# A change to a kernel

A Trainium2 kernel in raw Bass. Each change is traced through the code before it is run; then its result is given, and at the end why.

## The inputs

From the reference program:

~~~python
kernel_name = 'mk_xattn_ffn_d1_seqx_r4_2ba1f2'
~~~

The reference program's inputs, by name, type and shape:

~~~text
x: float32 [8, 512, 256]
ctx_1024: float32 [8, 64, 256]
L0_ffn_w1: float32 [1024, 256]
L0_ffn_b1: float32 [1024]
L0_ffn_w2: float32 [256, 1024]
L0_ffn_b2: float32 [256]
~~~

## The kernel

This version passes the check below. Parts that the changes do not touch are left out, as marked.

~~~python
import math
import concourse.bass as bass
from concourse import mybir
from contextlib import ExitStack
BIG = 1e30
B, T, D = 8, 512, 256
I = 64
HID = 1024
P = 128
W = 64
CH = T // W
HR = I // 2
SLOTS = HR + CH
TW = 32
NC = T // TW
NQ = P // TW
NU = 2 * NC
EW = 2 * TW + 1
KH = D // P
EPS = 1e-5
LOADS = 4
CL = NC // LOADS
UL = 2 * CL
NG = NU // 4
QUADS = T // P
CQ = CH // QUADS
QUAD_ORDER = (1, 2, 0, 3)
PIECE_AT = (30, 20, 10, 2, 0)
TURNS_FIRST = 3
INNER = PIECE_AT.index(2)
SHIFTS = (128.0, 255.0, 127.0, 31.75, 2032.0, -1.0, 1.0, EPS, 1.984375)
NH = HID // P
OT = D // P
ACT_ONE, W_ONE = 16.0, 64.0
WARM = (10, 7, 2)
QMAX, QMIN = 127.0, -128.0
def align_ffn_kernel(nc: bass.Bass, x, ctx_in, w1, b1, w2, b2, out):
    f32, bf16, i16 = mybir.dt.float32, mybir.dt.bfloat16, mybir.dt.int16
    ALU, ACT = mybir.AluOpType, mybir.ActivationFunctionType
    tiles_in = x.rearrange("b (c p) d -> p b c d", p=P)
    tiles_out = out.rearrange("b (c p) d -> p b c d", p=P)
    ctx_v = ctx_in.rearrange("(q h) i d -> (h i) q d", h=2)
    with ExitStack() as ctx:
        def sb(name, shape, dt=f32):
            return ctx.enter_context(nc.sbuf_tensor(name, shape, dt))
        def bank(name, shape, dt=f32):
            return ctx.enter_context(nc.psum_tensor(name, shape, dt))
        def sem(name):
            return ctx.enter_context(nc.semaphore(name))
        X = sb("X", [P, NU, D])
        XT = sb("XT", [P, 2, UL, KH, P])
# ... lines 52 to 66 left out
        S = sb("S", [P, NQ, D])
# ... lines 68 to 76 left out
        ST = sb("ST", [P, NQ, KH, 2, I])
        aa = sb("aa", [P, 2, I])
        E = sb("E", [P, SLOTS, EW])
        Dm = sb("Dm", [P, SLOTS, W + 1])
        M = sb("M", [P, SLOTS, W + 1])
        R = sb("R", [P, SLOTS + 1, W + 1])
        carry = sb("carry", [P, SLOTS + 1])
        init0 = sb("init0", [P, 1])
        NL = sb("NL", [P, SLOTS, W + 1], bf16)
        A = sb("A", [P, SLOTS, W], bf16)
        code = sb("code", [P, SLOTS, W], bf16)
        Y = sb("Y", [P, SLOTS, W + 1], bf16)
# ... lines 89 to 128 left out
        ident = sb("ident", [P, P])
# ... lines 130 to 138 left out
        w1T = sb("w1T", [P, KH, HID], bf16)
# ... lines 140 to 150 left out
        PB = R[:, :, :].rearrange("p s w -> p (s w)").bitcast(bf16)[:, 0:NG * 4 * P].rearrange(
            "p (g t w) -> p g t w", g=NG, t=4)
        stats2 = sb("stats2", [P, NU, 6])
        mv2 = sb("mv2", [P, NU, 2])
        std2 = sb("std2", [P, NU])
        rstd2 = sb("rstd2", [P, NU])
        var_scaled = sb("var_scaled", [P, NU])
        xq_both = Dm[:, :, :].rearrange("p s w -> p (s w)")[:, 0:4 * D * 2]
        xq_int = xq_both[:, 0:4 * D].bitcast(i16).rearrange("p (a t d) -> p a t d", a=2, t=4)
# ... lines 160 to 163 left out
        early = h_int[:, :, :, :].rearrange("p a n t -> p (a n t)").bitcast(f32)
# ... lines 165 to 170 left out
        res = E[:, :, :].rearrange("p s u -> p (s u)")[:, 0:8 * D].rearrange("p (a t d) -> p a t d", a=2, t=4)
        bank01 = [bank("h0", [P, 512]), bank("h1", [P, 512])]
        bank23 = [bank("e0", [P, 2, D]), bank("e1", [P, 2, D])]
        bank4 = bank("t4", [P, 2, 4 * P], bf16)
        bank5 = bank("t5", [P, 512])
        bank67 = [bank("y0", [P, 2, D]), bank("y1", [P, 2, D])]
        turn5 = bank5[:, :].bitcast(bf16)
        flat4 = bank4[:, :, :].rearrange("p a b -> p (a b)")
        hidden_banks = [bank01[0], bank01[1], bank5]
        turn_banks = [bank01[0], bank01[1], flat4.bitcast(f32), bank5]
        x_in = [[sem(f"x_in{k}{a}") for a in range(2)] for k in range(LOADS)]
        ctx_loaded = sem("ctx_loaded")
        w_loaded = sem("w_loaded")
        masks_made = sem("masks_made")
        shifts_made = sem("shifts_made")
        length_order = sem("length_order")
        cells_early = sem("cells_early")
        cells_squared = sem("cells_squared")
        w_shift = sem("w_shift")
# ... lines 190 to 203 left out
        prods_made = sem("prods_made")
# ... lines 205 to 210 left out
        dve_order = sem("dve_order")
        parts_ready = sem("parts_ready")
        spread_done = sem("spread_done")
        sum_copied = sem("sum_copied")
        lanes_made = sem("lanes_made")
        ctx_centred = sem("ctx_centred")
        ctx_len_ready = sem("ctx_len_ready")
        step_done = sem("step_done")
        back_done = sem("back_done")
        cells_done = sem("cells_done")
        x1_ready = sem("x1_ready")
        var2_ready = sem("var2_ready")
        tokens_quantised = sem("tokens_quantised")
        hq_ready = sem("hq_ready")
        res_ready = sem("res_ready")
        std_ready = sem("std_ready")
        ctxT_copied = sem("ctxT_copied")
        aa_copied = sem("aa_copied")
        xT_copied = sem("xT_copied")
        rooted = sem("rooted")
        w_rounded = sem("w_rounded")
# ... lines 232 to 240 left out
        aligned = sem("aligned")
# ... lines 242 to 244 left out
        def tile_of(k, b):
            return B * QUAD_ORDER.index(k) + b
        def quad_of(g):
            return QUAD_ORDER[g // 2]
        def batch_of(g, t):
            return 4 * (g % 2) + t
        dist_banks = [bank23[0], bank23[1], bank67[0], bank67[1]]
        def spread_bank(k):
            bank_of = dist_banks[LOADS - 1 if k < LOADS - 1 else 0]
            return bank_of[:, :, :].rearrange("p a b -> p (a b)")[:, UL * k:UL * k + UL]
        path_dram = [nc.dram_tensor(f"path_dram{e}", (P, SLOTS, W), bf16) for e in range(2)]
        def store_path(queue, p, e):
            lo, hi = PIECE_AT[p], PIECE_AT[p - 1] if p else SLOTS
            flags, at = (A, lo) if e == 0 else (flags_rev, SLOTS - hi)
            queue.dma_start(path_dram[e].ap()[:, at:at + hi - lo, :], flags[:, at:at + hi - lo, :]).then_inc(path_out[p], 16)
        def load_path(queue, k, h, e, cc):
            c = CQ * QUAD_ORDER[k] + cc
            row, slot = (CH * h + c, c) if e == 0 else (2 * CH + CH * h + CH - 1 - c, c + 1)
            src = bass.AP(path_dram[e], (row * SLOTS + slot) * W, [[W, HR], [TW * SLOTS * W, NQ], [1, W]])
            at = I * h + HR * e
            dst = PB[at:at + HR, 2 * k:2 * k + 2, :, :].rearrange("i g t w -> i (g t) w")[:, h:8:2, W * cc:W * cc + W]
            queue.dma_start(dst, src).then_inc(path_in[k], 16)
        def back_count(lo):
            return 2 + 4 * (SLOTS - lo) + max(0, SLOTS - max(lo, HR))
        def load_x(queue, k, a):
            queue.dma_start(X[:, tile_of(k, B // 2 * a):tile_of(k, B // 2 * a) + B // 2, :],
                            tiles_in[:, B // 2 * a:B // 2 * a + B // 2, k, :]).then_inc(x_in[k][a], 16)
        def hidden_index(g, n):
            return NH * (g + 1) + n if g else n
        def clips_of(g):
            return (NH // 2) * (g + 2)
        block = ctx.enter_context(nc.Block())
        @block.sync
        def _(sp):
            sp.dma_start(S[:, :, :], ctx_v).then_inc(ctx_loaded, 16)
            for k in range(LOADS):
                for a in range(2):
                    load_x(sp, k, a)
            sp.wait_ge(dot_done, LOADS)
            sp.dma_start(w1_raw[:, :, :], w1.rearrange("(p n) d -> p n d", n=NH)).then_inc(w_loaded, 16)
            sp.dma_start(w2_raw[:, :, :], w2.rearrange("(n p) d -> p n d", p=P)).then_inc(w_loaded, 16)
# ... lines 286 to 310 left out
            for t in range(4):
                sp.wait_ge(res_ready, 4 * g + t + 1)
                sp.dma_start(tiles_out[:, batch_of(g, t), quad_of(g), :], res[:, g % 2, t, :]).then_inc(last_stored, 16)
            sp.wait_ge(last_stored, 64)
            for a in range(2):
# ... lines 316 to 318 left out
        def _(pool):
            nc.gpsimd.memset(ident[:, :], 0.0).then_inc(ident_made, 1)
            pool.wait_ge(ident_made, 1)
            nc.gpsimd.affine_select(out=ident[:, :], in_=ident[:, :], compare_op=ALU.not_equal, fill=1.0, base=0,
# ... lines 323 to 364 left out
            def spread_of(k):
                us = slice(UL * k, UL * k + UL)
                pool.wait_ge(moments_made, UL * (k + 1))
                nc.gpsimd.tensor_tensor(mean_gap[:, us], stats[:, us, 1], stats[:, us, 4],
                                        ALU.subtract).then_inc(spread_order, 1)
                nc.gpsimd.tensor_tensor(half_sums[:, us], stats[:, us, 2], stats[:, us, 5],
                                        ALU.add).then_inc(spread_order, 1)
                pool.wait_ge(spread_order, 5 * k + 1)
                nc.gpsimd.tensor_scalar(gap_scaled[:, us], mean_gap[:, us], math.sqrt(D) / 2, 0.0, ALU.mult,
                                        ALU.add).then_inc(spread_order, 1)
                pool.wait_ge(spread_order, 5 * k + 3)
                nc.gpsimd.tensor_tensor(gap_square[:, us], gap_scaled[:, us], gap_scaled[:, us],
                                        ALU.mult).then_inc(spread_order, 1)
                pool.wait_ge(spread_order, 5 * k + 4)
                nc.gpsimd.tensor_tensor(centred_sum[:, us], gap_square[:, us], half_sums[:, us],
                                        ALU.add).then_inc(spread_order, 1)
                pool.wait_ge(spread_order, 5 * k + 5)
                if k == 0:
                    pool.wait_ge(lanes_made, 2)
                nc.gpsimd.tensor_tensor(spread_parts[:, k, :, :], centred_sum[:, us].unsqueeze(2).to_broadcast([P, B, NQ]),
                                        quarter[:, :].unsqueeze(1).to_broadcast([P, B, NQ]), ALU.mult).then_inc(parts_ready, 1)
            def token_lengths(k):
                us = slice(UL * k, UL * k + UL)
                pool.wait_ge(rstd_ready, k + 1)
                pool.wait_ge(sum_copied, k + 1)
                nc.gpsimd.tensor_tensor(bb_part[:, us], spread_sum[:, us], rstd[:, us], ALU.mult).then_inc(length_order, 1)
                pool.wait_ge(length_order, 2 * k + 1)
# ... lines 392 to 395 left out
                if k >= 2:
                    pool.wait_ge(prods_made, 4 * (k - 1))
                nc.gpsimd.tensor_tensor(
                    lengths[:, k % 2, :, :].rearrange("p (h c) i -> p h c i", h=2),
                    aa[:, :, :].unsqueeze(2).to_broadcast([P, 2, CL, I]),
                    bb[:, us].rearrange("p (h c) -> p h c", h=2).unsqueeze(3).to_broadcast([P, 2, CL, I]),
                    ALU.add).then_inc(lengths_made, 1)
            pool.wait_ge(ctx_split, 1)
            nc.gpsimd.tensor_tensor(S_r1[:, :, :], S[:, :, :], S_hi[:, :, :], ALU.subtract).then_inc(ctx_rest, 1)
# ... lines 405 to 410 left out
            for g in range(NG - 1):
                for h in range(2):
                    pool.wait_ge(res_ready, 4 * g + 2 * h + 2)
                    b = batch_of(g, 2 * h)
                    nc.gpsimd.dma_start(tiles_out[:, b:b + 2, quad_of(g), :], res[:, g % 2, 2 * h:2 * h + 2, :],
                                        accum_op=ALU.add).then_inc(out_stored[g % 2][h], 16)
        @block.scalar
        def _(act):
            def roots(k):
                halves = (norms[:, k, :, 0:HR], mirrored[:, k, :, :])
                for e in range(2):
                    act.wait_ge(prods_made, 4 * k + 3 + e)
                    nc.scalar.activation(halves[e], halves[e], ACT.Relu).then_inc(clamped, 1)
                if k == 1:
# ... lines 425 to 431 left out
            def spread(k):
                act.wait_ge(spread_done, k + 1)
                if k == 0:
                    act.wait_ge(shifts_made, len(SHIFTS))
                eps_at = SHIFTS.index(EPS)
                nc.scalar.activation(std[:, UL * k:UL * k + UL], spread_bank(k), ACT.Sqrt, bias=shifts[:, eps_at:eps_at + 1],
                                     scale=1.0 / D).then_inc(std_ready, 1)
                nc.scalar.activation(spread_sum[:, UL * k:UL * k + UL], spread_bank(k), ACT.Copy).then_inc(sum_copied, 1)
            act.wait_ge(ident_made, 2)
            nc.scalar.activation(table_in[:, :], ident[:, 0:1], ACT.Sqrt).then_inc(table_ready, 1)
            def copy_xT(k, j):
                n = k * (UL // 2) + j
                act.wait_ge(xT_done, n + 1)
                if k >= 2 and j == 0:
                    act.wait_ge(dot_done, k - 1)
                nc.scalar.activation(XT[:, k % 2, 2 * j:2 * j + 2, :, :].rearrange("p u k n -> p (u k n)"),
                                     turn_banks[n % 4][:, :], ACT.Copy).then_inc(xT_copied, 1)
            act.wait_ge(ctx_loaded, 16)
            nc.scalar.activation(S_hi[:, :, :], S[:, :, :], ACT.Copy).then_inc(ctx_split, 1)
            act.wait_ge(ctx_mean, 1)
            for q in range(NQ):
# ... lines 453 to 456 left out
            for b in range(2):
                act.wait_ge(ctxT_done, b + 1)
                src = bank67[b][:, :, :].rearrange("p j d -> p (j d)").rearrange("p (m i) -> p m i", i=I)
                for e in range(2):
                    rows = src[:, :, 0:HR] if e == 0 else src[:, :, I - 1:HR - 1:-1]
                    nc.scalar.activation(ST[:, 2 * b:2 * b + 2, :, :, HR * e:HR * e + HR].rearrange("p q k h i -> p (q k h) i"),
                                         rows, ACT.Copy).then_inc(ctxT_copied, 1)
            act.wait_ge(aa_done, 1)
            src = bank5[:, 0:P].rearrange("p (h i) -> p h i", h=2)
            nc.scalar.activation(aa[:, :, 0:HR], src[:, :, 0:HR], ACT.Copy).then_inc(aa_copied, 1)
            nc.scalar.activation(aa[:, :, HR:I], src[:, :, I - 1:HR - 1:-1], ACT.Copy).then_inc(aa_copied, 1)
            for j in range(TURNS_FIRST, UL // 2):
                copy_xT(0, j)
# ... lines 470 to 481 left out
            act.wait_ge(ctx_rest, 1)
            nc.scalar.activation(S_mid[:, :, :], S_r1[:, :, :], ACT.Copy).then_inc(ctx_split, 1)
            act.wait_ge(w_loaded, 64)
            nc.scalar.activation(w_int[:, 0, :], w1_raw[:, :, :].rearrange("p n d -> p (n d)"), ACT.Copy,
                                 scale=W_ONE).then_inc(w_rounded, 1)
            nc.scalar.activation(w_int[:, 1, :], w2_raw[:, :, :].rearrange("p n d -> p (n d)"), ACT.Copy,
                                 scale=W_ONE).then_inc(w_rounded, 1)
            nc.scalar.activation(b1_int[:, :], b1_raw[:, :], ACT.Copy, scale=W_ONE).then_inc(w_rounded, 1)
            nc.scalar.activation(b2_int[:, :], b2_raw[:, :], ACT.Copy, scale=W_ONE).then_inc(w_rounded, 1)
            w_parts = [t.rearrange("p a b -> p (a b)") for t in (w1_q, w2_q)]
            act.wait_ge(shifts_made, len(SHIFTS))
            act.wait_ge(w_rounded, 4)
            for half, part in enumerate(w_parts):
                nc.scalar.activation(part, w_int[:, half, :], ACT.Relu, bias=shifts[:, 0:1]).then_inc(w_shift, 1)
            nc.scalar.activation(b1_q[:, :], b1_int[:, :], ACT.Relu, bias=shifts[:, 0:1]).then_inc(b_shift, 1)
            nc.scalar.activation(b2_q[:, :], b2_int[:, :], ACT.Relu, bias=shifts[:, 0:1]).then_inc(b_shift, 1)
            for half, part in enumerate(w_parts):
                act.wait_ge(w_shift, half + 1)
                nc.scalar.activation(part, part, ACT.Relu, bias=shifts[:, 1:2], scale=-1.0).then_inc(w_clip, 1)
            act.wait_ge(b_shift, 2)
            nc.scalar.activation(b1_q[:, :], b1_q[:, :], ACT.Relu, bias=shifts[:, 1:2], scale=-1.0).then_inc(b_shift, 1)
# ... lines 503 to 519 left out
                    m = n - NH // 2
                    dst = w2T[:, 2 * m:2 * m + 2, :].rearrange("p m n -> p (m n)")
                nc.scalar.activation(dst, src, ACT.Identity, bias=shifts[:, 2:3], scale=-1.0).then_inc(wT_copied, 1)
            def deviation(g):
                act.wait_ge(var2_ready, g + 2)
                nc.scalar.activation(std2[:, 4 * g:4 * g + 4], var_scaled[:, 4 * g:4 * g + 4], ACT.Sqrt).then_inc(std2_ready, 1)
            def deviation_half(j):
                act.wait_ge(var2_ready, j + 1)
                nc.scalar.activation(std2[:, 2 * j:2 * j + 2], var_scaled[:, 2 * j:2 * j + 2], ACT.Sqrt).then_inc(std2_ready, 1)
            def copy_half(j):
                act.wait_ge(xqT_done, j + 1)
                half = slice(2 * P * j, 2 * P * j + 2 * P)
                nc.scalar.activation(xqT[:, 0, :, half], bank4[:, :, half], ACT.Copy).then_inc(xqT_copied, 1)
            def round_half(j, n):
                i = NH * j + n
                act.wait_ge(h_done, i + 1)
                nc.scalar.activation(h_int[:, 0, n, 2 * P * j:2 * P * j + 2 * P], hidden_banks[i % 3][:, 0:2 * P], ACT.Identity,
                                     bias=b1_s[:, n:n + 1], scale=1.0 / W_ONE).then_inc(h_rounded, 1)
            def copy_xqT(g, k):
                if k == 0:
                    act.wait_ge(xqT_done, g + 2)
                    if g >= 2:
                        act.wait_ge(h_done, hidden_index(g - 1, 0))
                nc.scalar.activation(xqT[:, g % 2, k, :], bank4[:, k, :], ACT.Copy).then_inc(xqT_copied, 1)
            def round_hidden(g, n):
                i = hidden_index(g, n)
                act.wait_ge(h_done, i + 1)
                if g >= 2 and n == 0:
                    act.wait_ge(hq_ready, clips_of(g - 2))
                nc.scalar.activation(h_int[:, g % 2, n, :], hidden_banks[i % 3][:, :], ACT.Identity, bias=b1_s[:, n:n + 1],
                                     scale=1.0 / W_ONE).then_inc(h_rounded, 1)
# ... lines 551 to 561 left out
            act.wait_ge(cells_done, 4)
            store_path(act, INNER + 1, 1)
            for p in range(INNER + 1):
                act.wait_ge(path_out[p], 32)
            for k in range(2):
                for e in range(2):
                    for cc in range(CQ):
                        load_path(act, k, 1, e, cc)
            act.wait_ge(b_clip, 2)
            deviation_half(0)
            copy_half(0)
            deviation_half(1)
            for n in range(NH):
                round_half(0, n)
                if n == 4:
                    copy_half(1)
            for n in range(NH):
                round_half(1, n)
                if n == 3:
                    deviation(1)
            for m in range(2):
# ... lines 583 to 592 left out
        def _(v):
            own = [0]
            def link(ins):
                own[0] += 1
                ins.then_inc(dve_order, 1)
                v.wait_ge(dve_order, own[0])
# ... lines 599 to 603 left out
            for q in range(NQ):
                nc.vector.bn_stats(ctx_stats[:, q, :], S[:, q, :]).then_inc(dve_order, 1)
            own[0] += NQ
            v.wait_ge(dve_order, own[0])
# ... lines 608 to 616 left out
            def masks():
# ... lines 618 to 627 left out
                link(nc.vector.tensor_scalar(order[:, :, :], order_low[:, :, :], 1.0, None, ALU.add))
                nc.vector.tensor_scalar(init0[:, :], first[:, :], -BIG, BIG, ALU.mult, ALU.add).then_inc(dve_order, 1)
                nc.vector.tensor_scalar(Dm[:, 1:SLOTS, 0], Dm[:, 1:SLOTS, 0], 1.0, first[:, :], ALU.mult,
                                        ALU.add).then_inc(dve_order, 1)
                nc.vector.tensor_tensor(last_row[:, :], upper[:, 0:CH], lower[:, 1:CH + 1], ALU.add).then_inc(dve_order, 1)
                nc.vector.tensor_scalar(other[:, :], column_batch[:, :, :, :].rearrange("p e h c -> p (e h c)"), odd_batch[:, :],
                                        None, ALU.subtract).then_inc(dve_order, 1)
                nc.vector.tensor_scalar(lower_big[:, :], is_lower[:, :], BIG, None, ALU.mult).then_inc(dve_order, 1)
                nc.vector.tensor_tensor(own_slot[:, :], upper[:, :], lower[:, :], ALU.add).then_inc(dve_order, 1)
                nc.vector.tensor_tensor(order_gap[:, :], order[:, 2, :], order[:, 1, :], ALU.subtract).then_inc(dve_order, 1)
                own[0] += 7
                v.wait_ge(dve_order, own[0])
                nc.vector.scalar_tensor_tensor(out=order_back[:, 0:W], in0=order_gap[:, :], scalar=is_lower[:, :], in1=order[:, 1, :],
                                               op0=ALU.mult, op1=ALU.add).then_inc(dve_order, 1)
                nc.vector.tensor_scalar(Dm[:, 1:SLOTS, 0], Dm[:, 1:SLOTS, 0], BIG, None, ALU.mult).then_inc(dve_order, 1)
                nc.vector.scalar_tensor_tensor(out=other[:, :], in0=other[:, :], scalar=BIG, in1=other[:, :], op0=ALU.mult,
# ... lines 644 to 647 left out
            def distances(k):
# ... lines 649 to 651 left out
                nc.vector.tensor_tensor(part, flat, rstd[:, UL * k:UL * k + UL].unsqueeze(2).to_broadcast([P, UL, I]),
                                        ALU.mult).then_inc(prods_made, 1)
                v.wait_ge(prods_made, 4 * k + 1)
                v.wait_ge(lengths_made, k + 1)
                for rows in (slice(HR, I), slice(0, HR)):
                    nc.vector.tensor_tensor(part[:, :, rows], part[:, :, rows], lengths[:, k % 2, :, rows],
                                            ALU.add).then_inc(prods_made, 1)
                v.wait_ge(prods_made, 4 * k + 2)
                nc.vector.stream_shuffle(mirrored[:, k, :, :].rearrange("p (h c) i -> p h c i", h=2),
                                         part[:, :, HR:I].rearrange("p (h c) i -> p h c i", h=2)[:, :, ::-1, :],
                                         mirror).then_inc(prods_made, 1)
            def moments(k, j):
                if j % (B // 2) == 0:
                    v.wait_ge(x_in[k][j // (B // 2)], 16)
                nc.vector.bn_stats(stats[:, UL * k + j, :], X[:, tile_of(k, j), :]).then_inc(moments_made, 1)
            def scales(k):
                us = slice(UL * k, UL * k + UL)
                v.wait_ge(std_ready, k + 1)
                nc.vector.reciprocal(rstd[:, us], std[:, us]).then_inc(rstd_ready, 1)
                v.wait_ge(rstd_ready, k + 1)
            def to_chunks(lo, hi):
                for a in range(2):
                    nc.vector.transpose(Dm[:, lo:hi, 1 + TW * a:1 + TW * a + TW],
                                        E[:, lo:hi, (TW + 1) * a:(TW + 1) * a + TW]).then_inc(skewed, 1)
# ... lines 676 to 679 left out
            def not_left(s):
                return nc.vector.tensor_tensor(NL[:, s, 1:W + 1], M[:, s, W:0:-1], R[:, s + 1, W - 1::-1], ALU.is_le)
            def diagonal(s):
                return nc.vector.tensor_tensor(A[:, s, :], R[:, s, W - 1::-1], M[:, s, W:0:-1], ALU.is_le)
            steps = [0]
            scan_at = []
            def signal(ins):
                steps[0] += 1
                ins.then_inc(step_done, 1)
            def meeting_row(c):
                if c == 0:
                    return nc.vector.tensor_scalar(meet[:, :], R[:, HR, :], last_row[:, 0:1], None, ALU.mult)
                return nc.vector.scalar_tensor_tensor(out=meet[:, :], in0=R[:, HR + c, :], scalar=last_row[:, c:c + 1],
                                                      in1=meet[:, :], op0=ALU.mult, op1=ALU.add)
# ... lines 694 to 715 left out
            def load_moments(k):
                for j in range(UL):
                    moments(k, j)
# ... lines 719 to 727 left out
            masks()
            v.wait_ge(rooted, 2 * LOADS)
            to_chunks(0, SLOTS // 4)
            v.wait_ge(skewed, 2)
# ... lines 732 to 747 left out
            nc.vector.scalar_tensor_tensor(out=meet_at[:, :], in0=meet_cost[:, :], scalar=best[:, :], in1=order[:, 0, :],
                                           op0=ALU.is_equal, op1=ALU.mult).then_inc(dve_order, 1)
            nc.vector.tensor_scalar(bests[:, 0, :], other[:, :], best[:, :], None, ALU.add).then_inc(dve_order, 1)
            own[0] += 2
            signal(diagonal(HR - 1))
# ... lines 753 to 756 left out
            v.wait_ge(dve_order, own[0])
            nc.vector.tensor_scalar(bests[:, 1, :], columns, 0.0, best_at[:, :], ALU.mult, ALU.add).then_inc(dve_order, 1)
            own[0] += 1
            signal(diagonal(HR + 1))
# ... lines 761 to 775 left out
            def start_at(k):
                return nc.vector.scalar_tensor_tensor(out=NL_start[:, k, :], in0=order_back[:, :], scalar=start_slots[:, k:k + 1],
                                                      in1=NL_more[:, k, :], op0=ALU.not_equal, op1=ALU.mult)
            v.wait_ge(step_done, steps[0])
            def steps_of(s):
                return nc.vector.scalar_tensor_tensor(out=code[:, s, :], in0=A[:, s, :], scalar=1.0,
                                                      in1=NL[:, s, 1:W + 1], op0=ALU.add, op1=ALU.mult)
            def on_path(lo, hi):
                nc.vector.tensor_scalar(A[:, lo:hi, W - 1::-1], Y[:, lo:hi, 0:W], 1.0, None, ALU.is_equal).then_inc(cells_done, 1)
                for_lower = Y[:, hi - 1:lo - 1:-1, 0:W] if lo else Y[:, hi - 1::-1, 0:W]
                nc.vector.tensor_scalar(flags_rev[:, SLOTS - hi:SLOTS - lo, :], for_lower, 1.0, None,
                                        ALU.is_equal).then_inc(cells_done, 1)
            def add_row(g, h):
                v.wait_ge(aligned, 2 * (g + 1))
                xv = X[:, 4 * g + h:4 * g + 4:2, :]
                nc.vector.tensor_tensor(xv, bank23[h][:, :, :], xv, ALU.add).then_inc(x1_ready, 1)
            def add_half(j):
                for h in range(2):
                    v.wait_ge(aligned, 2)
                    nc.vector.tensor_tensor(X[:, 2 * j + h, :], bank23[h][:, j, :], X[:, 2 * j + h, :], ALU.add).then_inc(x1_ready, 1)
            def spread_half(j):
                for h in range(2):
                    v.wait_ge(x1_ready, 2 * j + h + 1)
                    nc.vector.bn_stats(stats2[:, 2 * j + h, :], X[:, 2 * j + h, :]).then_inc(dve_order, 1)
                own[0] += 2
                v.wait_ge(dve_order, own[0])
                for t in range(2 * j, 2 * j + 2):
                    nc.vector.bn_aggr(mv2[:, t, :], stats2[:, t, :]).then_inc(dve_order, 1)
                own[0] += 2
                v.wait_ge(dve_order, own[0])
                nc.vector.tensor_scalar(var_scaled[:, 2 * j:2 * j + 2], mv2[:, 2 * j:2 * j + 2, 1], EPS,
                                        1.0 / (ACT_ONE * ACT_ONE), ALU.add, ALU.mult).then_inc(var2_ready, 1)
            def quantise_half(j):
                v.wait_ge(std2_ready, j + 1)
                link(nc.vector.reciprocal(rstd2[:, 2 * j:2 * j + 2], std2[:, 2 * j:2 * j + 2]))
                for t in range(2 * j, 2 * j + 2):
                    nc.vector.tensor_scalar(xq_int[:, 0, t, :], X[:, t, :], mv2[:, t, 0:1], rstd2[:, t:t + 1],
                                            ALU.subtract, ALU.mult).then_inc(dve_order, 1)
                own[0] += 2
                v.wait_ge(dve_order, own[0])
                nc.vector.tensor_scalar(xq[:, 0, 2 * j:2 * j + 2, :], xq_int[:, 0, 2 * j:2 * j + 2, :], QMIN, QMAX, ALU.max,
                                        ALU.min).then_inc(tokens_quantised, 1)
            def clip_half(j, m):
                v.wait_ge(h_rounded, NH * j + 2 * m + 2)
                half = slice(2 * P * j, 2 * P * j + 2 * P)
                nc.vector.tensor_scalar(hq[:, 0, 2 * m:2 * m + 2, half], h_int[:, 0, 2 * m:2 * m + 2, half], 0.0, QMAX,
                                        ALU.max, ALU.min).then_inc(hq_ready, 1)
            def add_aligned(g):
                for h in range(2):
                    add_row(g, h)
            def spread_of(g):
                for h in range(2):
                    v.wait_ge(x1_ready, 2 * g + h + 3)
                    for j in range(2):
                        t = 4 * g + h + 2 * j
                        nc.vector.bn_stats(stats2[:, t, :], X[:, t, :]).then_inc(dve_order, 1)
                own[0] += 4
                v.wait_ge(dve_order, own[0])
                for t in range(4 * g, 4 * g + 4):
                    nc.vector.bn_aggr(mv2[:, t, :], stats2[:, t, :]).then_inc(dve_order, 1)
                own[0] += 4
                v.wait_ge(dve_order, own[0])
                nc.vector.tensor_scalar(var_scaled[:, 4 * g:4 * g + 4], mv2[:, 4 * g:4 * g + 4, 1], EPS,
                                        1.0 / (ACT_ONE * ACT_ONE), ALU.add, ALU.mult).then_inc(var2_ready, 1)
            def quantise(g):
                v.wait_ge(std2_ready, g + 2)
                link(nc.vector.reciprocal(rstd2[:, 4 * g:4 * g + 4], std2[:, 4 * g:4 * g + 4]))
                for t in range(4):
                    u = 4 * g + t
                    nc.vector.tensor_scalar(xq_int[:, g % 2, t, :], X[:, u, :], mv2[:, u, 0:1], rstd2[:, u:u + 1],
                                            ALU.subtract, ALU.mult).then_inc(dve_order, 1)
                own[0] += 4
                v.wait_ge(dve_order, own[0])
                if g >= 2:
                    v.wait_ge(xqT_done, g)
                nc.vector.tensor_scalar(xq[:, g % 2, :, :], xq_int[:, g % 2, :, :], QMIN, QMAX, ALU.max,
                                        ALU.min).then_inc(tokens_quantised, 1)
            def clip_hidden(g, m):
                v.wait_ge(h_rounded, hidden_index(g, 2 * m + 2))
                if g >= 2 and m == 0:
                    v.wait_ge(y_done, 4 * (g - 1))
                nc.vector.tensor_scalar(hq[:, g % 2, 2 * m:2 * m + 2, :], h_int[:, g % 2, 2 * m:2 * m + 2, :], 0.0, QMAX,
                                        ALU.max, ALU.min).then_inc(hq_ready, 1)
            def finish(g, t0, t1):
                h = t0 // 2
                u0 = 4 * g + t0
                v.wait_ge(y_done, 4 * g + 2 * h + 2)
                if g >= 2:
                    v.wait_ge(out_stored[g % 2][h], 16 * (g // 2))
                nc.vector.scalar_tensor_tensor(
                    out=res[:, g % 2, t0:t1, :].rearrange("p j d -> p (j d)"),
                    in0=bank67[h][:, t0 % 2:t0 % 2 + t1 - t0, :].rearrange("p j d -> p (j d)"),
                    scalar=1.0 / (ACT_ONE * W_ONE),
                    in1=X[:, u0:u0 + t1 - t0, :].rearrange("p j d -> p (j d)"),
                    op0=ALU.mult, op1=ALU.add).then_inc(res_ready, t1 - t0)
            start_at(CH).then_inc(back_done, 1)
            steps_of(SLOTS - 1).then_inc(back_done, 1)
            n = 2
            scan_n = 0
            for s in range(SLOTS - 1, -1, -1):
# ... lines 876 to 886 left out
                if s >= HR - 1:
                    nc.vector.tensor_tensor_scan(Y[:, s, :], NL_start[:, s - HR + 1, :], enter[:, s % 2, :],
                                                 bcarry[:, s + 1:s + 2], ALU.is_le, ALU.add).then_inc(back_done, 1)
                else:
                    nc.vector.tensor_tensor_scan(Y[:, s, :], NL[:, s, :], enter[:, s % 2, :], bcarry[:, s + 1:s + 2],
                                                 ALU.is_lt, ALU.add).then_inc(back_done, 1)
                n += 1
                scan_n = n
                if s:
                    steps_of(s - 1).then_inc(back_done, 1)
                    n += 1
                if s >= HR:
                    start_at(s - HR).then_inc(back_done, 1)
                    n += 1
            v.wait_ge(back_done, n)
            on_path(0, PIECE_AT[-2])
            v.wait_ge(ctx_split, 2)
            nc.vector.tensor_tensor(S_lo[:, :, :], S_r1[:, :, :], S_mid[:, :, :], ALU.subtract).then_inc(ctx_rest, 1)
            add_half(0)
            spread_half(0)
            add_half(1)
            quantise_half(0)
            spread_half(1)
            add_row(1, 0)
            quantise_half(1)
            add_row(1, 1)
            clip_half(0, 0)
            clip_half(0, 1)
            spread_of(1)
            clip_half(0, 2)
            clip_half(0, 3)
            quantise(1)
            for m in range(NH // 2):
                if m == 2:
                    add_aligned(2)
                clip_half(1, m)
            for g in range(NG):
                if g + 2 < NG:
                    spread_of(g + 2)
                if g == 0:
# ... lines 927 to 945 left out
        def _(pe):
            pe.wait_ge(ident_made, 2)
            def ctx_T():
                pe.wait_ge(ctx_centred, NQ)
                for b in range(2):
                    flat = bank67[b][:, :, :].rearrange("p j d -> p (j d)")
                    for m in range(4):
                        q, k = 2 * b + m // KH, m % KH
                        mm = nc.tensor.transpose(flat[:, m * P:m * P + P], Sc[:, q, k * P:k * P + P], ident[:, :])
                    mm.then_inc(ctxT_done, 1)
                pe.wait_ge(ctx_len_ready, 1)
                for q in range(NQ):
                    mm = nc.tensor.matmul(bank5[TW * q:TW * q + TW, 0:P], ctx_lens[:, q, :], ident[:, :],
                                          start=True, stop=True)
                mm.then_inc(aa_done, 1)
            def dots(k):
                flat = dist_banks[k][:, :, :].rearrange("p a b -> p (a b)")
                pe.wait_ge(xT_copied, (UL // 2) * (k + 1))
                for h in range(2):
                    for a in range(CL):
                        at = (CL * h + a) * I
                        for kk in range(KH):
                            for q in range(NQ):
                                mm = nc.tensor.matmul(flat[TW * q:TW * q + TW, at:at + I],
                                                      XT[:, k % 2, 2 * q + h, kk, TW * a:TW * a + TW],
                                                      ST[:, q, kk, h, :], start=(kk == 0), stop=(kk == KH - 1))
                mm.then_inc(dot_done, 1)
            def spread_rows(k):
                pe.wait_ge(parts_ready, k + 1)
                if k == LOADS - 1:
                    pe.wait_ge(prods_made, 1)
                for q in range(NQ):
                    mm = nc.tensor.matmul(spread_bank(k)[TW * q:TW * q + TW, :], lane[:, :],
                                          spread_parts[:, k, 2 * q:2 * q + 2, :].rearrange("p h a -> p (h a)"),
                                          start=True, stop=True)
                mm.then_inc(spread_done, 1)
            def turns(k):
                for j in range(UL // 2):
                    n = k * (UL // 2) + j
                    if n == TURNS_FIRST:
                        ctx_T()
                    if j % 2 == 0:
                        pe.wait_ge(x_in[k][j // 2], 16)
                    if n == 3:
                        pe.wait_ge(aa_copied, 2)
                    if n >= 4:
                        pe.wait_ge(xT_copied, n - 3)
                    for m in range(4):
                        mm = nc.tensor.transpose(turn_banks[n % 4][:, m * P:m * P + P],
                                                 X[:, tile_of(k, 2 * j + m // KH), (m % KH) * P:(m % KH) * P + P],
                                                 ident[:, :])
                    mm.then_inc(xT_done, 1)
            turns(0)
            turns(1)
# ... lines 1000 to 1003 left out
            dots(1)
            pe.wait_ge(std_ready, 1)
            pe.wait_ge(sum_copied, 1)
            spread_rows(1)
            turns(3)
            pe.wait_ge(std_ready, 2)
            pe.wait_ge(sum_copied, 2)
            spread_rows(2)
            dots(2)
            spread_rows(3)
            pe.wait_ge(std_ready, 3)
            pe.wait_ge(sum_copied, 3)
            dots(3)
            pe.wait_ge(pool_const, 4)
            pe.wait_ge(w_clip, 2)
            for n in range(NH):
                if n >= 2:
                    pe.wait_ge(wT_copied, n - 1)
                for m in range(4):
                    if n < NH // 2:
                        src = w1_q[:, 2 * n + m // KH, (m % KH) * P:(m % KH) * P + P]
                    else:
                        hh = 2 * (n - NH // 2) + m // OT
                        src = w2_q[:, m % OT, hh::NH]
                    mm = nc.tensor.transpose((flat4, turn5)[n % 2][:, m * P:m * P + P], src, ident_bf[:, :])
                mm.then_inc(wT_done, 1)
            def align(g, j):
                pe.wait_ge(path_in[g // 2], 16 * 8)
                if g >= 1 and j == 0:
                    pe.wait_ge(x1_ready, 2 * g + 2)
                for part, third in enumerate((S_hi, S_mid, S_lo)):
                    for h in range(2):
                        at = I * h
                        mm = nc.tensor.matmul(bank23[h][:, j, :], PB[at:at + I, g, 2 * j + h, :],
                                              third[at:at + I, batch_of(g, 2 * j) // 2, :], start=(part == 0), stop=(part == 2))
                mm.then_inc(aligned, 1)
            def tokens_T(g):
                pe.wait_ge(tokens_quantised, g + 2)
                pe.wait_ge(xqT_copied, 2 * g)
                for t in range(4):
                    for k in range(KH):
                        mm = nc.tensor.transpose(bank4[:, k, t * P:t * P + P], xq[:, g % 2, t, k * P:k * P + P],
                                                 ident_bf[:, :])
                mm.then_inc(xqT_done, 1)
            def tokens_T_half(j):
                pe.wait_ge(tokens_quantised, j + 1)
                if j:
                    pe.wait_ge(xqT_copied, j)
                for t in range(2 * j, 2 * j + 2):
                    for k in range(KH):
                        mm = nc.tensor.transpose(bank4[:, k, t * P:t * P + P], xq[:, 0, t, k * P:k * P + P], ident_bf[:, :])
                mm.then_inc(xqT_done, 1)
            def hidden_half(j, n):
                i = NH * j + n
                if n == 0:
                    pe.wait_ge(xqT_copied, j + 1)
                if i >= 3:
                    pe.wait_ge(h_rounded, i - 2)
                for k in range(KH):
                    mm = nc.tensor.matmul(hidden_banks[i % 3][:, 0:2 * P], w1T[:, k, n * P:n * P + P],
                                          xqT[:, 0, k, 2 * P * j:2 * P * j + 2 * P], start=(k == 0), stop=(k == KH - 1))
                mm.then_inc(h_done, 1)
            def hidden(g, n):
                i = hidden_index(g, n)
                if n == 0:
                    pe.wait_ge(xqT_copied, 2 * (g + 1))
                pe.wait_ge(h_rounded, i - 2)
                for k in range(KH):
                    mm = nc.tensor.matmul(hidden_banks[i % 3][:, :], w1T[:, k, n * P:n * P + P], xqT[:, g % 2, k, :],
                                          start=(k == 0), stop=(k == KH - 1))
                mm.then_inc(h_done, 1)
            def output(g, part):
                t, n0 = part // 2, (part % 2) * (NH // 2)
                if g == 0 and t % 2 == 0:
                    pe.wait_ge(hq_ready, (NH * (t // 2) + n0 + NH // 2) // 2)
                if g >= 1 and part < 2:
                    pe.wait_ge(hq_ready, clips_of(g - 1) + (n0 + NH // 2) // 2)
                if g >= 1 and part % 4 == 0:
                    pe.wait_ge(res_ready, 4 * (g - 1) + t + 2)
                bias = g == NG - 1
                if bias and n0 == 0:
                    nc.tensor.matmul(bank67[t // 2][:, t % 2, :], ones[:, :], b2_rows[:, :], start=True, stop=False)
                for n in range(n0, n0 + NH // 2):
                    mm = nc.tensor.matmul(bank67[t // 2][:, t % 2, :], hq[:, g % 2, n, t * P:t * P + P], w2T[:, n, :],
                                          start=(n == 0 and not bias), stop=(n == NH - 1))
                if n0:
                    mm.then_inc(y_done, 1)
            pe.wait_ge(ctx_rest, 2)
            pe.wait_ge(pool_const, 16)
            pe.wait_ge(b_clip, 2)
            pe.wait_ge(wT_copied, NH)
            def keep_warm(count):
                for i in range(count):
                    nc.tensor.matmul(bank67[0][:, :, :].rearrange("p j d -> p (j d)"), w1T[:, 0, 0:P], w1T[:, 0, 0:512],
                                     start=True, stop=True)
            keep_warm(WARM[0])
            align(0, 0)
            align(0, 1)
            keep_warm(WARM[1])
            align(1, 0)
            align(1, 1)
            tokens_T_half(0)
            keep_warm(WARM[2])
            for n in range(NH):
                hidden_half(0, n)
                if n == 4:
                    tokens_T_half(1)
            for n in range(NH):
                hidden_half(1, n)
                if n >= 4:
                    output(0, n - 4)
                if n in (5, 7):
                    align(2, n // 2 - 2)
            tokens_T(1)
            for g in range(NG):
                for n in range(NH):
                    if g + 1 < NG:
                        hidden(g + 1, n)
                    if g:
                        output(g, n)
                    elif n % 2:
                        output(0, n // 2 + 4)
                    if g + 3 < NG and n == 3:
# ... lines 1127 to 1130 left out
_INS = ['x', 'ctx_1024', 'L0_ffn_w1', 'L0_ffn_b1', 'L0_ffn_w2', 'L0_ffn_b2']
def kernel(**inputs):
# ... lines 1133 to 1138 left out
    for name in _INS:
        a = _np.ascontiguousarray(inputs[name])
        arrays[f"in_{name}_dram"] = a
        args.append(nc.dram_tensor(f"in_{name}_dram", a.shape, _mybir.dt.from_np(a.dtype), kind="ExternalInput").ap())
    args.append(nc.dram_tensor("out_dram", (B, T, D), _mybir.dt.float32, kind="ExternalOutput").ap())
# ... lines 1144 to 1147 left out
~~~

## The check

Each version is built for the chip and then run in the instruction-level simulator with its race detector on. The run must end, and the outputs must be finite and agree with the reference within bounds. A version can fail by a data race, a semaphore race, a deadlock, NaN or inf, wrong values, a read of memory that it has not written, or a refusal by the build. The simulator fills memory that was never written with NaN and refuses most reads of bytes that still belong to an earlier tile. The race detector takes semaphore waits and drains, with what follows from them, as order. Queue order serves between TensorE's matmuls and transposes, except in the row-tile case below; on another engine it does not order a compute instruction's write after an earlier compute instruction's read, whatever the distance. It also counts as data races, when nothing orders them, two engines on one PSUM bank and 32-partition quadrant, reads included; two matmuls from different row tiles of one tiling mode into one bank and quadrant; and two Pool instructions in which different Q7 cores both read or both write the same 16 partitions, the cores being counted from each operand's start partition. A wait on an engine's compute instruction covers its earlier compute instructions. Most reads of SBUF or PSUM bytes last written under another tensor's name are refused, padding included.

## Change 1, to the kernel above

~~~diff
--- before.py
+++ after.py
@@ -32,7 +32,7 @@
 NH = HID // P
 OT = D // P
 ACT_ONE, W_ONE = 16.0, 64.0
-WARM = (10, 7, 2)
+WARM = (10, 5, 2)
 QMAX, QMIN = 127.0, -128.0
 def align_ffn_kernel(nc: bass.Bass, x, ctx_in, w1, b1, w2, b2, out):
     f32, bf16, i16 = mybir.dt.float32, mybir.dt.bfloat16, mybir.dt.int16
@@ -177,6 +177,9 @@
         turn5 = bank5[:, :].bitcast(bf16)
         flat4 = bank4[:, :, :].rearrange("p a b -> p (a b)")
         hidden_banks = [bank01[0], bank01[1], bank5]
+        early_bank = [bank01[0], bank5]
+        def early_sum(g, j, h):
+            return (bank23, bank67)[j][h][:, 0, :] if g == 0 else early_bank[h][:, D * j:D * j + D]
         turn_banks = [bank01[0], bank01[1], flat4.bitcast(f32), bank5]
         x_in = [[sem(f"x_in{k}{a}") for a in range(2)] for k in range(LOADS)]
         ctx_loaded = sem("ctx_loaded")
@@ -219,6 +222,9 @@
         back_done = sem("back_done")
         cells_done = sem("cells_done")
         x1_ready = sem("x1_ready")
+        x_placed = sem("x_placed")
+        sums_read = sem("sums_read")
+        sums_copied = [sem(f"sums_copied{g}") for g in range(2)]
         var2_ready = sem("var2_ready")
         tokens_quantised = sem("tokens_quantised")
         hq_ready = sem("hq_ready")
@@ -526,6 +532,15 @@
             def deviation_half(j):
                 act.wait_ge(var2_ready, j + 1)
                 nc.scalar.activation(std2[:, 2 * j:2 * j + 2], var_scaled[:, 2 * j:2 * j + 2], ACT.Sqrt).then_inc(std2_ready, 1)
+            def copy_sums(j):
+                act.wait_ge(sums_read, 2 * j + 2)
+                for h in range(2):
+                    nc.scalar.activation(X[:, 2 * j + h, :], early_sum(0, j, h), ACT.Copy).then_inc(sums_copied[0], 1)
+            def copy_next():
+                act.wait_ge(aligned, 4)
+                for h in range(2):
+                    nc.scalar.activation(X[:, 4 + h:8:2, :], early_bank[h][:, :].rearrange("p (j d) -> p j d", j=2),
+                                         ACT.Copy).then_inc(sums_copied[1], 1)
             def copy_half(j):
                 act.wait_ge(xqT_done, j + 1)
                 half = slice(2 * P * j, 2 * P * j + 2 * P)
@@ -568,8 +583,11 @@
                     for cc in range(CQ):
                         load_path(act, k, 1, e, cc)
             act.wait_ge(b_clip, 2)
+            copy_sums(0)
             deviation_half(0)
+            copy_next()
             copy_half(0)
+            copy_sums(1)
             deviation_half(1)
             for n in range(NH):
                 round_half(0, n)
@@ -789,16 +807,11 @@
                 v.wait_ge(aligned, 2 * (g + 1))
                 xv = X[:, 4 * g + h:4 * g + 4:2, :]
                 nc.vector.tensor_tensor(xv, bank23[h][:, :, :], xv, ALU.add).then_inc(x1_ready, 1)
-            def add_half(j):
+            def spread_half(j):
+                v.wait_ge(aligned, j + 1)
                 for h in range(2):
-                    v.wait_ge(aligned, 2)
-                    nc.vector.tensor_tensor(X[:, 2 * j + h, :], bank23[h][:, j, :], X[:, 2 * j + h, :], ALU.add).then_inc(x1_ready, 1)
-            def spread_half(j):
-                for h in range(2):
-                    v.wait_ge(x1_ready, 2 * j + h + 1)
-                    nc.vector.bn_stats(stats2[:, 2 * j + h, :], X[:, 2 * j + h, :]).then_inc(dve_order, 1)
-                own[0] += 2
-                v.wait_ge(dve_order, own[0])
+                    nc.vector.bn_stats(stats2[:, 2 * j + h, :], early_sum(0, j, h)).then_inc(sums_read, 1)
+                v.wait_ge(sums_read, 2 * j + 2)
                 for t in range(2 * j, 2 * j + 2):
                     nc.vector.bn_aggr(mv2[:, t, :], stats2[:, t, :]).then_inc(dve_order, 1)
                 own[0] += 2
@@ -807,6 +820,7 @@
                                         1.0 / (ACT_ONE * ACT_ONE), ALU.add, ALU.mult).then_inc(var2_ready, 1)
             def quantise_half(j):
                 v.wait_ge(std2_ready, j + 1)
+                v.wait_ge(sums_copied[0], 2 * j + 2)
                 link(nc.vector.reciprocal(rstd2[:, 2 * j:2 * j + 2], std2[:, 2 * j:2 * j + 2]))
                 for t in range(2 * j, 2 * j + 2):
                     nc.vector.tensor_scalar(xq_int[:, 0, t, :], X[:, t, :], mv2[:, t, 0:1], rstd2[:, t:t + 1],
@@ -825,7 +839,10 @@
                     add_row(g, h)
             def spread_of(g):
                 for h in range(2):
-                    v.wait_ge(x1_ready, 2 * g + h + 3)
+                    if g == 1:
+                        v.wait_ge(sums_copied[1], h + 1)
+                    else:
+                        v.wait_ge(x1_ready, 2 * (g - 2) + h + 1)
                     for j in range(2):
                         t = 4 * g + h + 2 * j
                         nc.vector.bn_stats(stats2[:, t, :], X[:, t, :]).then_inc(dve_order, 1)
@@ -902,19 +919,13 @@
             on_path(0, PIECE_AT[-2])
             v.wait_ge(ctx_split, 2)
             nc.vector.tensor_tensor(S_lo[:, :, :], S_r1[:, :, :], S_mid[:, :, :], ALU.subtract).then_inc(ctx_rest, 1)
-            add_half(0)
             spread_half(0)
-            add_half(1)
             quantise_half(0)
             spread_half(1)
-            add_row(1, 0)
             quantise_half(1)
-            add_row(1, 1)
-            clip_half(0, 0)
-            clip_half(0, 1)
             spread_of(1)
-            clip_half(0, 2)
-            clip_half(0, 3)
+            for m in range(NH // 2):
+                clip_half(0, m)
             quantise(1)
             for m in range(NH // 2):
                 if m == 2:
@@ -979,6 +990,13 @@
                                           spread_parts[:, k, 2 * q:2 * q + 2, :].rearrange("p h a -> p (h a)"),
                                           start=True, stop=True)
                 mm.then_inc(spread_done, 1)
+            def place_tokens(g):
+                for t in range(4):
+                    if g == 0:
+                        mm = nc.tensor.matmul(early_sum(g, t // 2, t % 2), ident[:, :], X[:, t, :], start=True, stop=False)
+                    elif t < 2:
+                        mm = nc.tensor.matmul(early_bank[t][:, :], ident[:, :], X[:, 4 + t:8:2, :], start=True, stop=False)
+                mm.then_inc(x_placed, 1)
             def turns(k):
                 for j in range(UL // 2):
                     n = k * (UL // 2) + j
@@ -1029,13 +1047,19 @@
                 mm.then_inc(wT_done, 1)
             def align(g, j):
                 pe.wait_ge(path_in[g // 2], 16 * 8)
-                if g >= 1 and j == 0:
-                    pe.wait_ge(x1_ready, 2 * g + 2)
+                if g == 2 and j == 0:
+                    pe.wait_ge(tokens_quantised, 2)
+                    pe.wait_ge(sums_copied[0], 2)
+                if g >= 3 and j == 0:
+                    pe.wait_ge(x1_ready, 2 * (g - 2))
+                early = g < 2
                 for part, third in enumerate((S_hi, S_mid, S_lo)):
                     for h in range(2):
                         at = I * h
-                        mm = nc.tensor.matmul(bank23[h][:, j, :], PB[at:at + I, g, 2 * j + h, :],
-                                              third[at:at + I, batch_of(g, 2 * j) // 2, :], start=(part == 0), stop=(part == 2))
+                        sums = early_sum(g, j, h) if early else bank23[h][:, j, :]
+                        mm = nc.tensor.matmul(sums, PB[at:at + I, g, 2 * j + h, :],
+                                              third[at:at + I, batch_of(g, 2 * j) // 2, :], start=(part == 0 and not early),
+                                              stop=(part == 2 and (g != 1 or j == 1)))
                 mm.then_inc(aligned, 1)
             def tokens_T(g):
                 pe.wait_ge(tokens_quantised, g + 2)
@@ -1057,6 +1081,7 @@
                 i = NH * j + n
                 if n == 0:
                     pe.wait_ge(xqT_copied, j + 1)
+                    pe.wait_ge(sums_copied[1], 2)
                 if i >= 3:
                     pe.wait_ge(h_rounded, i - 2)
                 for k in range(KH):
@@ -1074,6 +1099,8 @@
                 mm.then_inc(h_done, 1)
             def output(g, part):
                 t, n0 = part // 2, (part % 2) * (NH // 2)
+                if part == 0 and g == 0:
+                    pe.wait_ge(sums_copied[0], 4)
                 if g == 0 and t % 2 == 0:
                     pe.wait_ge(hq_ready, (NH * (t // 2) + n0 + NH // 2) // 2)
                 if g >= 1 and part < 2:
@@ -1092,16 +1119,20 @@
             pe.wait_ge(pool_const, 16)
             pe.wait_ge(b_clip, 2)
             pe.wait_ge(wT_copied, NH)
+            pe.wait_ge(prods_made, 4 * LOADS)
+            pe.wait_ge(std_ready, LOADS)
+            pe.wait_ge(sum_copied, LOADS)
+            for g in range(2):
+                place_tokens(g)
             def keep_warm(count):
                 for i in range(count):
-                    nc.tensor.matmul(bank67[0][:, :, :].rearrange("p j d -> p (j d)"), w1T[:, 0, 0:P], w1T[:, 0, 0:512],
+                    nc.tensor.matmul(bank01[1][:, :], w1T[:, 0, 0:P], w1T[:, 0, 0:512],
                                      start=True, stop=True)
             keep_warm(WARM[0])
-            align(0, 0)
-            align(0, 1)
+            for g in range(2):
+                for j in range(2):
+                    align(g, j)
             keep_warm(WARM[1])
-            align(1, 0)
-            align(1, 1)
             tokens_T_half(0)
             keep_warm(WARM[2])
             for n in range(NH):
@@ -1114,7 +1145,8 @@
                     output(0, n - 4)
                 if n in (5, 7):
                     align(2, n // 2 - 2)
-            tokens_T(1)
+                if n == 6:
+                    tokens_T(1)
             for g in range(NG):
                 for n in range(NH):
                     if g + 1 < NG:
~~~

### Trace

1. Hunks in order.
 - WARM[1] goes from 7 to 5.
 - `early_bank = [bank01[0], bank5]` and `early_sum` name PSUM places for groups 0 and 1.
 - New semaphores: `x_placed`, `sums_read`, `sums_copied[0..1]`.
 - ACT gains `copy_sums(j)` and `copy_next()`, which copy PSUM into X tiles 0-7.
 - DVE loses `add_half` and the group-1 `add_row` calls. `spread_half` reads PSUM, and the `x1_ready` counts are re-based.
 - The `clip_half(0, m)` calls move after `spread_of(1)`.
 - PE gains `place_tokens`, which puts X into PSUM by identity matmuls. `align` accumulates on it for g<2, and align(2) has new waits.
 - `hidden_half` and `output` gain waits. `keep_warm` moves to bank01[1], and `tokens_T(1)` moves to n==6.

2. Places and sizes. `early_sum(0,j,h)` gives bank23[h][:,0,:] for j=0 and bank67[h][:,0,:] for j=1: four banks, 256 fp32 each. For g=1, h=0 uses bank01[0] and h=1 uses bank5, at columns 0-255 (j=0) and 256-511 (j=1). `X[:, 4 + t:8:2, :]` holds tiles 4+t and 6+t, which match j=0 and j=1. The mapping agrees with tile 4g+2j+h. A moving operand of 2x256 = 512 fp32 columns fits one bank.

3. Does any `start=True` wipe an open group? The Trainium skill's PSUM page says `first_mm` clears the whole bank's bits over the written quadrants. Group 0 places once in each of four banks; group 1 places once in each of two, covering all 512 columns. `align` then has `start=(part == 0 and not early)`, false for g<2, so all three parts add. keep_warm starts only in bank01[1], which no open group uses. The sums stay intact.
 - The identity matmul returns X, and the three thirds follow. Only the order of fp32 additions changes; earlier it was sum plus X.
 - For g=1, `stop` comes only with j=1, and `copy_next` waits for aligned 4, after both halves.

4. Are the six banks free when `place_tokens` writes?
 - bank01 held turns: dots(3) waited for xT_copied 16.
 - bank5 held odd weight turns: `wT_copied` NH is awaited just before.
 - bank23 and bank67 held distances, read by DVE's first multiply: `prods_made` 16 covers four per load, as the printed 4k+1, 4k+2 and 4k+3+e confirm.
 - Spread banks are read by ACT's Sqrt and Copy: `std_ready` 4 and `sum_copied` 4.
 
 All are closed by printed waits, and none of their producers depends on later PE work.

5. Are the place's inputs ready? X tiles 0-7 are load k=1 (QUAD_ORDER starts with 1), for which turns(1) waited on both x_in[1] semaphores. ident_made 2 was awaited. S_lo is covered by `ctx_rest` 2.

6. Do row tiles collide? `align` uses partitions 0-63 for h=0 and 64-127 for h=1. Each h has its own bank in every case: bank23[0]/bank67[0]/bank01[0] against bank23[1]/bank67[1]/bank5. Two 64-row tiles never share one. The place uses all 128 rows, another tiling mode, with keep_warm(10) between. The listed conflict concerns different row tiles of one mode, so it does not apply to this pair; accumulation follows PE order. This is still the least familiar new pairing.

7. PSUM readers against writers. `spread_half(0)` waits for aligned 1 and reads bank23, while PE goes on to bank67, bank01[0], bank5, bank01[1] and bank4. `spread_half(1)` waits for aligned 2 and reads bank67. ACT's `copy_sums(0)` waits for sums_read 2, so DVE has left bank23; `copy_sums(1)` waits for 4, so DVE has left bank67. While ACT copies bank23, DVE may read bank67: different banks. `copy_next` reads bank01[0] and bank5, which DVE does not touch here.

8. Reuse of those banks. hidden_half(0,0) waits for sums_copied[1] 2 before writing bank01[0]; bank5 follows at i=2. align(2,0) waits for sums_copied[0] 2, which follows both readers of bank23. output(0,0) waits for sums_copied[0] 4 before bank67. All three close.

9. X as overwritten. `copy_sums` writes X after sums_read, which follows aligned, which follows the PE place reads; the DVE wait also covers its earlier moments reads. `copy_next` follows aligned 4 and, on the queue, an earlier sums_read wait. DVE reads X in `quantise_half` after sums_copied[0] 2j+2, and in `spread_of(1)` after sums_copied[1] h+1. `quantise(1)` and `finish` come later on DVE and are covered.

10. Counts. Each add_row gives two x1_ready through add_aligned(2) onward. spread_of(2) waits for 1 and 2, spread_of(3) for 3 and 4; align(3,0) waits for 2, the end of add_row(2). aligned still rises by one per align, reaching 6 at align(2,1), which is what add_row(2) awaits. var2_ready is 1, 2, 3 for half 0, half 1 and group 1, as before. In `spread_half` the bn_stats no longer count in dve_order, and `own[0] += 2` for them is gone too. Each new semaphore has a single incrementing engine.

11. Does the order deadlock? DVE spread_half(0) lets ACT run copy_sums(0) and deviation_half(0); DVE quantise_half(0) then lets PE turn half 0. ACT's copy_next needs only aligned 4, which PE reaches with no wait inside the aligns but `path_in[0]`, whose ACT loads come before copy_sums(0) on ACT. copy_half(0) follows, then copy_sums(1) and deviation_half(1), fed by DVE spread_half(1). DVE quantise_half(1) and spread_of(1) need only finished copies. At PE n=4, tokens_T_half(1) finds tokens_quantised 2.

12. Is tokens_T(1) at n==6 too early? It waits for tokens_quantised 3 and xqT_copied 2, so bank4 is emptied. quantise(1) needs deviation(1), which ACT issues after round_half(1,3), needing h_done 12; PE has issued i=14 by then. DVE reaches quantise(1) after clip_half(0,3), needing h_rounded 8. Only afterwards does DVE wait for aligned 6, which PE gives at n=7; hidden_half(1,7) needs h_rounded 13, which ACT reaches alone. output(0,0) at n=4 needs hq_ready 2 from clip_half(0,1). No cycle.

13. Removed DVE waits. The old x1_ready waits also ordered earlier reads before the Dm-aliased `xq_int` writes. The new `v.wait_ge(sums_read, 2 * j + 2)` follows on_path and S_lo and covers them.

14. Operand legality. bn_stats and ACT Copy read fp32 PSUM, one tensor input each, into SBUF; both engines may do so. `early = g < 2` is local to align and does not disturb the outer `early`. Other uses of x1_ready, if any, would be in left-out lines and cannot be judged.

15. Weighing. No fault was met. The riskiest access is `align` accumulating with 64-row tiles on a full-array place; PE order and the bank-per-h split close it. Next is reuse of bank67, closed by `pe.wait_ge(sums_copied[0], 4)`. The forecast is that the version passes.

Verdict before the run: it passes the check (chance of passing: 82 in 100).

### Result

The version passed the check.

## Why change 1 passed

A near version failed with a data race:

~~~text
PsumBankConflict: PSUM bank conflict (core 0): DVE READ(e0) and the earlier PE WRITE(e0) both use PSUM bank 2, partitions 0-31, and nothing orders them: the earlier instruction is PE instruction #405 and engine DVE is only synchronized with PE instructions through #400.
Prior Instruction I-2184 :  PE Matmult out=[dt.float32@e0_set+256:[[512, 128], [1, 256]]] in=[dt.bfloat16@S_lo_set+256:[[1024, 64], [1, 256]], dt.bfloat16@R_set+256:[[5330, 64], [1, 128]]] start_tensor_calc=False stop_tensor_calc=True tile_size=(64, 128) tile_position=(0, 0) 
[cut]
~~~

From that version to this one (the hunks that bear on the fault; 7 others are left out):

~~~diff
--- before.py
+++ after.py
@@ -178,4 +178,7 @@
         flat4 = bank4[:, :, :].rearrange("p a b -> p (a b)")
         hidden_banks = [bank01[0], bank01[1], bank5]
+        early_bank = [bank01[0], bank5]
+        def early_sum(g, j, h):
+            return (bank23, bank67)[j][h][:, 0, :] if g == 0 else early_bank[h][:, D * j:D * j + D]
         turn_banks = [bank01[0], bank01[1], flat4.bitcast(f32), bank5]
         x_in = [[sem(f"x_in{k}{a}") for a in range(2)] for k in range(LOADS)]
@@ -529,7 +533,13 @@
                 act.wait_ge(var2_ready, j + 1)
                 nc.scalar.activation(std2[:, 2 * j:2 * j + 2], var_scaled[:, 2 * j:2 * j + 2], ACT.Sqrt).then_inc(std2_ready, 1)
-            def copy_sums(g, h):
-                act.wait_ge(aligned, 2 * g + 2)
-                nc.scalar.activation(X[:, 4 * g + h:4 * g + 4:2, :], (bank23, bank67)[g][h][:, :, :], ACT.Copy).then_inc(x1_copied, 1)
+            def copy_sums(j):
+                act.wait_ge(sums_read, 2 * j + 2)
+                for h in range(2):
+                    nc.scalar.activation(X[:, 2 * j + h, :], early_sum(0, j, h), ACT.Copy).then_inc(sums_copied[0], 1)
+            def copy_next():
+                act.wait_ge(aligned, 4)
+                for h in range(2):
+                    nc.scalar.activation(X[:, 4 + h:8:2, :], early_bank[h][:, :].rearrange("p (j d) -> p j d", j=2),
+                                         ACT.Copy).then_inc(sums_copied[1], 1)
             def copy_half(j):
                 act.wait_ge(xqT_done, j + 1)
@@ -802,7 +811,6 @@
                 v.wait_ge(aligned, j + 1)
                 for h in range(2):
-                    nc.vector.bn_stats(stats2[:, 2 * j + h, :], bank23[h][:, j, :]).then_inc(dve_order, 1)
-                own[0] += 2
-                v.wait_ge(dve_order, own[0])
+                    nc.vector.bn_stats(stats2[:, 2 * j + h, :], early_sum(0, j, h)).then_inc(sums_read, 1)
+                v.wait_ge(sums_read, 2 * j + 2)
                 for t in range(2 * j, 2 * j + 2):
                     nc.vector.bn_aggr(mv2[:, t, :], stats2[:, t, :]).then_inc(dve_order, 1)
@@ -983,7 +992,9 @@
                 mm.then_inc(spread_done, 1)
             def place_tokens(g):
-                for h in range(2):
-                    mm = nc.tensor.matmul((bank23, bank67)[g][h][:, :, :], ident[:, :], X[:, 4 * g + h:4 * g + 4:2, :],
-                                          start=True, stop=False)
+                for t in range(4):
+                    if g == 0:
+                        mm = nc.tensor.matmul(early_sum(g, t // 2, t % 2), ident[:, :], X[:, t, :], start=True, stop=False)
+                    elif t < 2:
+                        mm = nc.tensor.matmul(early_bank[t][:, :], ident[:, :], X[:, 4 + t:8:2, :], start=True, stop=False)
                 mm.then_inc(x_placed, 1)
             def turns(k):
@@ -1044,15 +1050,15 @@
                 if g == 2 and j == 0:
                     pe.wait_ge(tokens_quantised, 2)
-                    pe.wait_ge(x1_copied, 2)
+                    pe.wait_ge(sums_copied[0], 2)
                 if g >= 3 and j == 0:
                     pe.wait_ge(x1_ready, 2 * (g - 2))
                 early = g < 2
-                sums = bank67 if g == 1 else bank23
                 for part, third in enumerate((S_hi, S_mid, S_lo)):
                     for h in range(2):
                         at = I * h
-                        mm = nc.tensor.matmul(sums[h][:, j, :], PB[at:at + I, g, 2 * j + h, :],
+                        sums = early_sum(g, j, h) if early else bank23[h][:, j, :]
+                        mm = nc.tensor.matmul(sums, PB[at:at + I, g, 2 * j + h, :],
                                               third[at:at + I, batch_of(g, 2 * j) // 2, :], start=(part == 0 and not early),
-                                              stop=(part == 2 and not (early and j == 0)))
+                                              stop=(part == 2 and (g != 1 or j == 1)))
                 mm.then_inc(aligned, 1)
             def tokens_T(g):
@@ -1094,5 +1101,5 @@
                 t, n0 = part // 2, (part % 2) * (NH // 2)
                 if part == 0 and g == 0:
-                    pe.wait_ge(x1_copied, 4)
+                    pe.wait_ge(sums_copied[0], 4)
                 if g == 0 and t % 2 == 0:
                     pe.wait_ge(hq_ready, (NH * (t // 2) + n0 + NH // 2) // 2)
~~~

It could most easily have broken where `spread_half(0)` reads PSUM after `v.wait_ge(aligned, j + 1)`, thus after `aligned` 1 only, while PE goes on to `align(0, 1)`.

The near version read `bank23[h][:, j, :]` and wrote both j there. Its message shows this: DVE READ(e0) against PE #405, a write at `e0_set+256` from `S_lo_set`, with DVE synchronised only through #400. `align` issues six matmuls, so if #400 ends `align(0, 0)`, the h=0, part 2 matmul of `align(0, 1)` is #405. The columns differ but the bank and partitions 0-31 are the same. The check's text counts that as a data race, and the PSUM page describes a hardware collision by bank and quadrant.

This version keeps the early wait but separates the banks: `return (bank23, bank67)[j][h][:, 0, :] if g == 0 else ...`, used by the placing, `align` and `spread_half`. After `aligned` 1, PE writes bank67, bank01[0], bank5, bank01[1] and bank4. It returns to bank23 in `align(2, 0)` only after `pe.wait_ge(sums_copied[0], 2)`. ACT copies bank23 only after `act.wait_ge(sums_read, 2 * j + 2)`, so DVE has finished reading. Bank67 is reused after `pe.wait_ge(sums_copied[0], 4)`.

The trace in hindsight. The forecast was right. Step 7 decided it, resting on the bank map of step 2; step 8 closed the reuse.

Step 7 is false in "While ACT copies bank23, DVE may read bank67": `quantise_half(0)` precedes `spread_half(1)` and waits for `sums_copied[0]` 2, so DVE reads bank67 after those copies.

Step 10 is false in "Each add_row gives two x1_ready": it gives one; `add_aligned(2)` calls it twice for two, so 2 ends `add_aligned(2)`.

Step 11 is false in "need only finished copies": `quantise_half(1)` also waits for `std2_ready` 2.

Step 12 is false in "which ACT reaches alone": `h_rounded` 13 is `round_half(1, 4)`, which ACT issues after `deviation(1)`, and that waits for `var2_ready` 3 from DVE's `spread_of(1)`. There is still no cycle, since `spread_of(1)` needs only ACT's earlier copies.

The pass settles, for the simulator, step 6's full-array and 64-row pairing and step 14's doubt about unseen uses of `x1_ready`.

To carry over. When a wait is loosened so that a reader starts after the first of several PSUM writes, check that the later writes go to another bank or quadrant, or are ordered after the reader as by a wait, since different columns of one bank do not separate two engines.
